# Modulated attention with relative positions, then a top-two expert layer

A Trainium2 kernel in raw Bass, and a series of changes to it. Each change is traced through the code, then its result is given.

The kernel normalises and modulates the tokens, runs multi-head attention with a clipped relative-position table, then routes every token to two of eight experts and adds the gated result. Each engine has its own instruction stream, and semaphores with counted increments order them. The main loop takes 16 batch items by 8 head pairs, with projections and routing steps slotted in through `M_SLOTS` and `X_SLOTS`. A closing sequence finishes the last items through `M_LAST` and `X_LAST` while the first expert jobs already run as `parts`, eight to a job. The tensor engine fills PSUM banks and `area`, the vector and scalar engines take the results out, and GpSimd normalises and scatters rows.

## The inputs

The reference program's inputs, by name, type and shape:

~~~text
L0_attn_q: float32 [16, 256, 128]
L0_attn_Wq: float32 [128, 128]
L0_attn_bq: float32 [128]
L0_attn_Wk: float32 [128, 128]
L0_attn_bk: float32 [128]
L0_attn_Wv: float32 [128, 128]
L0_attn_bv: float32 [128]
L0_attn_Wo: float32 [128, 128]
L0_attn_bo: float32 [128]
L0_attn_rel_table: float32 [129, 8]
L0_ffn_rw1: float32 [128, 512]
L0_ffn_rb1: float32 [512]
L0_ffn_rw2: float32 [512, 8]
L0_ffn_rb2: float32 [8]
L0_ffn_w1: float32 [8, 128, 512]
L0_ffn_b1: float32 [8, 512]
L0_ffn_w2: float32 [8, 512, 128]
L0_ffn_b2: float32 [8, 128]
L0_c: float32 [16, 128]
L0_wmod: float32 [128, 768]
~~~

## The kernel

This version passes the check below. Parts that the changes do not touch are left out, as marked.

~~~python
import concourse.bass as bass
from concourse import mybir
from contextlib import ExitStack
B, S, E = 16, 256, 128
H, D = 16, 8
REL = 64
HID, EXP = 512, 8
EPS = 1e-5
TT = B * S // 128
JB = S // 128
FP = mybir.dt.float32
FR = mybir.dt.float32r
U32 = mybir.dt.uint32
ALU = mybir.AluOpType
ACT = mybir.ActivationFunctionType
AX = mybir.AxisListType
def rep(ap, axis, n):
    shape = list(ap.shape)
    shape.insert(axis, n)
    return ap.unsqueeze(axis).broadcast_to(shape)
HG = H // 4
PAIRS = H // 2
STEPS = B * PAIRS
AHEAD = 6
SLOTS = 8
STAGES = 4
RINGS = 4
RW = 3 * REL
PITCH = 320
BASES = (2 * REL - 1, 0)
COLS = (0, S - RW)
FIRST = slice(0, 4)
REST = slice(4, TT)
LATE = B - 2
SENDS = {b: (b - 5,) for b in range(5, B - 1)}
SENDS[B - 1] = B - 6, B - 5
START = 7
M_SLOTS = ((("q23", 1),), (("k01", 1),), (("k23", 1),), (("logits", -3), ("v", 1)),
           (("y", -1), ("nh", 2)), (("u01", -2),), (("u23", -2),), (("q01", 2),))
X_SLOTS = ((), (("rank", -4),), (("turn", -2),), (("tally", 1 - B),), (("rows", -3),), (("back", -2),), (("t", -1),), ())
W_SLOTS = ((2, (1,)), (3, (0,)), (3, (1,)), None, (0, (0, 1)), (1, (0,)), (1, (1,)), (2, (0,)))
BY_ACT = ("y", "nh", "back")
M_LAST = (("logits", B - 3), ("y", B - 1), ("u01", B - 2), ("u23", B - 2), ("logits", B - 2), ("u01", B - 1),
          ("u23", B - 1), ("logits", B - 1))
X_LAST = (("turn", B - 2), ("rows", B - 3), ("t", B - 1), ("back", B - 2), ("turn", B - 1), ("rank", B - 3),
          ("rows", B - 2), ("back", B - 1), ("rows", B - 1), ("rank", B - 1))
M_OF, X_OF = {}, {}
M_DONE, X_DONE = {}, {}
M_FULL, X_FULL, M_TAKEN, X_TAKEN = {}, {}, {}, {}
def list_jobs(of, done, slots, last, filled, taken):
    full = dve = act = 0
    for b in range(B):
        for p in range(PAIRS):
            jobs = [(name, b + shift) for name, shift in slots[p]
                    if 0 <= b + shift < B and (name != "rank" or (b + shift) % 2)
                    and (name != "tally" or b == B - 1)]
            done[b, p] = full, dve, act
# ... lines 58 to 71 left out
list_jobs(M_OF, M_DONE, M_SLOTS, M_LAST, M_FULL, M_TAKEN)
list_jobs(X_OF, X_DONE, X_SLOTS, X_LAST, X_FULL, X_TAKEN)
def so_far(done, b, p):
    n = PAIRS * b + p + 1
    at = n // PAIRS, n % PAIRS
    return done[at] if at in done else done["end"]
CT = 512
CHUNKS = B * S // CT
CK = CT // 128
EARLY = slice(0, 2 * CK)
LATER = slice(2 * CK, TT)
HK = HID // 128
TOKENS = B * S
ET = 384
EK = ET // 128
MOST = -(-TOKENS // ET)
AREA = TOKENS + ET
ROW = E + 1
JOBS = (2 * TOKENS + EXP * (ET - 1)) // ET
UNUSED = EXP * AREA
KNOWN = 12
FULL = -(-(2 * S * KNOWN - EXP * (ET - 1)) // ET)
HELD = 10
PARTS = 2 * HK
DEEP = 4
AHEAD_PARTS = PARTS * (FULL - 1) + 1
SOONER = 34
NO_ROW = 2 * TOKENS
def program(nc, q, Wq, bq, Wk, bk, Wv, bv, Wo, bo, rel, rw1, rb1, rw2, rb2, w1, b1, w2, b2, c,
            wmod, out):
    x_v = q.rearrange("b (n p) e -> p (b n) e", p=128)
    out_v = out.rearrange("b (n p) e -> p (b n) e", p=128)
    with ExitStack() as ctx:
        def sb(name, shape, dt=FP):
            return ctx.enter_context(nc.sbuf_tensor(name, shape, dt))
        X = sb("X", [128, TT, E])
        ident = sb("ident", [128, 128])
        modT = sb("modT", [128, 6, B])
        mv = sb("mv", [128, TT, 2])
        rstd = sb("rstd", [128, TT])
        rw1_s = sb("rw1_s", [128, HID])
        rw2_s = sb("rw2_s", [128, HK, 128])
        rb1T = sb("rb1T", [128, HK])
        rb2T = sb("rb2T", [128, 1])
        b1T = sb("b1T", [128, EXP, HK])
        b2T = sb("b2T", [128, EXP])
        rows = sb("rows", [128, 2, RINGS, 2, ROW])
        slot_u = sb("slot_u", [128, 2, TT], U32)
        earlier = sb("earlier", [128, TT + 1, EXP])
        ones = sb("ones", [128, 128])
        p2 = sb("p2", [128, TT])
        firstrow = sb("firstrow", [128, JOBS], U32)
        expert = sb("expert", [128, JOBS], U32)
        fill = sb("fill", [128, EK, ROW])
        slots_d = nc.dram_tensor("slots_d", (UNUSED + ET, ROW), FP, kind="Internal").ap()
        filled = ctx.enter_context(nc.semaphore("filled"))
        sent = [ctx.enter_context(nc.semaphore(f"sent{k}")) for k in range(RINGS)]
        ahead = [(rw1_s[:], rw1),
                 (rw2_s[:, :, 0:EXP], rw2.rearrange("(k p) e -> p k e", p=128)),
                 (rb1T[:], rb1.rearrange("(k p) -> p k", p=128)),
                 (rb2T[0:EXP, :], rb2.rearrange("(e a) -> e a", a=1)),
                 (b1T[:], b1.rearrange("x (k p) -> p x k", p=128)),
                 (b2T[:], b2.rearrange("x p -> p x"))]
        pairs_d = nc.dram_tensor("pairs_d", (EXP, 2, 128, 2, HID), FP, kind="Internal").ap()
        block = ctx.enter_context(nc.Block(no_gpsimd_drain=True))
        def sm(name):
            return ctx.enter_context(nc.semaphore(name))
        planned = sm("planned")
        attention(nc, block, sm, planned, x_v, X, ident, modT, mv, rstd, Wq, bq, Wk, bk, Wv, bv, Wo, bo, rel, c, wmod,
                  ahead, rw1_s, rb1T, rw2_s, rb2T, w1, w2, pairs_d, rows, slot_u, earlier, ones,
                  slots_d, sent, p2, firstrow, expert, fill, filled, b1T, b2T, out_v)
# ... lines 143 to 145 left out
def shifted(b, p, n):
    return b + (p + n) // PAIRS, (p + n) % PAIRS
def before(b, p):
    return shifted(b, p, -1)
def attention(nc, block, sm, planned, x_v, X, ident, modT, mv, rstd, Wq, bq, Wk, bk, Wv, bv, Wo, bo, rel, c, wmod,
# ... lines 151 to 153 left out
    with ctx:
        def t(name, shape, dt=FP):
            return ctx.enter_context(nc.sbuf_tensor(name, shape, dt))
        dist_d = nc.dram_tensor("dist_d", (SLOTS, 2, 2, 128, PITCH), FP, kind="Internal").ap()
# ... lines 158 to 240 left out
        def early(name, shape, dt=FP):
            return attention_tiles.enter_context(nc.sbuf_tensor(name, shape, dt))
# ... lines 243 to 248 left out
        NS = early("NS", [128, 2, 2, 2, S])
        P = early("P", [128, 2, 2, 2, S])
        V = early("V", [128, 2, JB, HG, 4, HG, D])
        PT = early("PT", [128, 2, 4, 2 * S])
        attention_tiles.close()
        results_d = nc.dram_tensor("results_d", (2 * TOKENS, E), FP, kind="Internal").ap()
        with ExitStack() as weight_tiles:
            wUp = weight_tiles.enter_context(nc.sbuf_tensor("wUp", [128, DEEP, 2, HID], FR))
            wDown = weight_tiles.enter_context(nc.sbuf_tensor("wDown", [128, DEEP, 2, HID], FR))
# ... lines 258 to 262 left out
        F = t("F", [128, HK, ET])
        yE = t("yE", [128, 2, ET])
        FH = t("FH", [128, 2, HK, ET], FR)
        FL = t("FL", [128, 2, HK, ET], FR)
# ... lines 267 to 270 left out
        def pt(name, shape):
            return ctx.enter_context(nc.psum_tensor(name, shape, FP))
# ... lines 273 to 323 left out
        def of_tile(engine, j):
            return engine.value_load(expert[0:1, j:j + 1], min_val=0, max_val=EXP - 1)
        def arrivals(j):
            return 16 * (j // DEEP) + 16
# ... lines 328 to 330 left out
        W_DMAS = 1 + 4 + 4 + 1
        def pad(engine, experts):
            engine.wait_ge(table, 1)
            for x in experts:
                n = engine.value_load(cnt_u[0:1, x:x + 1], min_val=0, max_val=TOKENS)
                engine.dma_start(slots_d[bass.ds(n + AREA * x, ET), :].rearrange("(p k) e -> p k e", p=128),
                                 fill[:]).then_inc(filled, 16)
# ... lines 338 to 451 left out
        def _(pool):
# ... lines 453 to 461 left out
            def then(i):
                i.then_inc(pool_link, 1)
                links["n"] += 1
                pool.wait_ge(pool_link, links["n"])
            def stack(b, par, i):
# ... lines 467 to 472 left out
                pool.tensor_tensor(dst[:, par, at, :], xqk[:, i, :, :], part[:].bitcast(FP), ALU.subtract)\
                    .then_inc(stack_done, 1)
            def normalise(b):
                at = slice(2 * b, 2 * b + 2)
                then(pool.tensor_tensor(nrm[:], X[:, at, :], mv[:, at, 0:1].broadcast_to([128, 2, E]), ALU.subtract))
                pool.tensor_tensor(nrm[:], nrm[:], rep(rstd[:, at], 2, E), ALU.mult).then_inc(nrm_done, 1)
            def split_piece(n):
                pool.wait_ge(raw_in, 16 * n + 16)
# ... lines 481 to 513 left out
            def widen(b):
                pool.wait_ge(linv_done, b + 1)
                past(pool, ctx_full, b)
                pool.tensor_copy(linvD[:].rearrange("p q a g d -> p (q a g) d"),
                                 rep(linv[:].rearrange("p q a g -> p (q a g)"), 2, D)).then_inc(linv_wide, 1)
            def normalise_again(r):
                at = slice(2 * r, 2 * r + 2)
                pool.wait_ge(measured, 2 * r + 2)
                past(pool, x_full, X_FULL["turn", r - 1] if r > 0 else 0)
                then(pool.tensor_scalar(var2[:], mv2[:, :, 1], EPS, None, ALU.add))
                then(pool.tensor_tensor(rstd2[:], var2[:], power[:], ALU.pow))
                then(pool.tensor_tensor(tmp2[:], rstd2[:], rstd2[:], ALU.mult))
                then(pool.tensor_tensor(tmp2[:], tmp2[:], var2[:], ALU.mult))
                then(pool.tensor_scalar(tmp2[:], tmp2[:], -0.5, 1.5, ALU.mult, ALU.add))
                then(pool.tensor_tensor(rstd2[:], rstd2[:], tmp2[:], ALU.mult))
                then(pool.tensor_tensor(n2[:], X[:, at, :], mv2[:, :, 0:1].broadcast_to([128, 2, E]), ALU.subtract))
                pool.tensor_tensor(n2[:], n2[:], rep(rstd2[:], 2, E), ALU.mult).then_inc(norm2_done, 1)
            def mix(r, half):
                pool.wait_ge(squashed, 2 * r + half + 1)
                at = slice(2 * half, 2 * half + 2)
                pool.tensor_tensor(th[:, at, :], z[:, at, :], th[:, at, :], ALU.mult).then_inc(mix_done, 1)
            def fill_rows(r):
                pool.wait_ge(x_act, X_TAKEN["back", r][1])
                pool.tensor_copy(rows[:, 1, r % RINGS, :, 0:E], rows[:, 0, r % RINGS, :, 0:E])
                pool.tensor_copy(rows[:, :, r % RINGS, :, E:ROW].rearrange("p j k a -> p j (k a)"),
                                 token[:, :, 2 * r:2 * r + 2]).then_inc(moved, 1)
            def send(r):
                pool.wait_ge(slotted, r // 2 + 1)
                pool.wait_ge(moved, r + 1)
                for j in range(2):
                    for k in range(2):
                        n = 2 * r + k
                        pool.indirect_dma_start(
                            out=slots_d,
                            out_offset=bass.IndirectOffsetOnAxis(ap=slot_u[:, j, n:n + 1], axis=0),
                            in_=rows[:, j, r % RINGS, k, :], in_offset=None).then_inc(sent[r % RINGS], 16)
            def send_result(j):
                pool.wait_ge(y_rows, j + 1)
# ... lines 552 to 557 left out
            for b in range(B):
# ... lines 559 to 574 left out
                if b < B - 2:
# ... lines 576 to 578 left out
                    else:
                        pool.wait_ge(m_full, so_far(M_DONE, b - 1, 4)[0])
                    normalise(b + 2)
                if live:
                    pool.wait_ge(m_dve, so_far(M_DONE, b, 1)[1])
                    stack(b + 1, (b + 1) % 2, 2)
                for r in SENDS.get(b, ()):
                    send(r)
                if live:
                    pool.wait_ge(m_dve, so_far(M_DONE, b, 2)[1])
                    stack(b + 1, (b + 1) % 2, 3)
                split_piece(b)
                if b > 1:
                    fill_rows(b - 2)
                if b > 1:
                    mix(b - 2, 0)
            normalise_again(B - 2)
            widen(B - 1)
            mix(B - 3, 1)
            normalise_again(B - 1)
            fill_rows(B - 2)
            send(B - 4)
            send(B - 3)
            fill_rows(B - 1)
            send(B - 2)
            send(B - 1)
            for j in range(JOBS):
                send_result(j)
            for c in range(CHUNKS):
                at = slice(CK * c, CK * c + CK)
                pool.wait_ge(gated, c + 1)
                pool.tensor_tensor(y2[:, at, :], y2[:, at, :], X[:, at, :], ALU.add).then_inc(added, 1)
        @block.scalar
        def _(act):
# ... lines 613 to 630 left out
            for n, at in enumerate((FIRST, REST)):
                act.wait_ge(var_done, n + 1)
                act.activation(rstd[:, at], mv[:, at, 1], ACT.Sqrt).then_inc(sqrt_done, 1)
            def exps(b, p):
                s = PAIRS * b + p
# ... lines 636 to 645 left out
            def gather(b, p):
                s = PAIRS * b + p
                for h in range(2):
                    act.wait_ge(turned, 2 * s + h + 1)
                    if p % 2 == 0 and h == 0:
                        past(act, values_done, HG * b + p // 2 - 1)
                    act.activation(PT[:, (p // 2) % 2, 2 * (p % 2) + h, :], psT[:, h, :], ACT.Copy)\
                        .then_inc(pt_done, 1)
            def take(name, b, bank):
                if name == "nh":
                    i = act.activation(hT[:], bank[:, S:2 * S], ACT.Identity, scale=modT[:, 1, b:b + 1],
                                       bias=modT[:, 0, b:b + 1])
                else:
                    i = act.activation(yT[:], bank[:, 0:S], ACT.Identity, scale=modT[:, 2, b:b + 1],
                                       bias=gabo[:, b:b + 1])
                i.then_inc(m_act, 1)
            def squash(r, half):
                act.wait_ge(m_dve, M_TAKEN[("u01", "u23")[half], r][0])
                at = slice(2 * half, 2 * half + 2)
                act.activation(th[:, at, :], z[:, at, :], ACT.Tanh, scale=0.5).then_inc(squashed, 1)
            def sums(b):
                act.wait_ge(ctx_full, b + 1)
                past(act, ctx_done, b)
                act.activation(lrow[:], psO[:, S:2 * S], ACT.Copy).then_inc(lrow_done, 1)
            def back(r, src):
                past(act, sent[r % RINGS], 64 * (r // RINGS))
                act.activation(rows[:, 0, r % RINGS, :, 0:E], src, ACT.Copy).then_inc(x_act, 1)
            def step(b, p):
                at = before(b, p)
# ... lines 675 to 690 left out
            def split_x(j):
                act.wait_ge(x_turned, j + 1)
                past(act, up, HK * (j - 1))
                act.activation(xH[:, j % 2, :], psX[:, 0:ET], ACT.Copy).then_inc(x_high, 1)
# ... lines 695 to 721 left out
            def part(j, k):
# ... lines 723 to 733 left out
                elif k == HK + 1 and j >= 2:
                    rows_out(j - 2)
            def parts(first, last):
                for n in range(first, last):
                    part(n // PARTS, n % PARTS)
            for b in range(B):
                if b == 1:
                    act.wait_ge(taken, 3)
                for p in range(PAIRS):
                    step(b, p)
            gather(B - 1, PAIRS - 1)
            sums(B - 1)
            split_x(0)
            act.wait_ge(m_full, M_FULL["y", B - 1])
            take("y", B - 1, banks[1])
            parts(0, 2)
            squash(B - 2, 0)
            squash(B - 2, 1)
            parts(2, 8)
            act.wait_ge(x_full, X_FULL["back", B - 2])
            back(B - 2, area)
            parts(8, 14)
            squash(B - 1, 0)
            squash(B - 1, 1)
            act.wait_ge(x_full, X_FULL["back", B - 1])
            back(B - 1, area)
            parts(14, SOONER)
            pad(act, range(EXP // 2, EXP))
            parts(SOONER, AHEAD_PARTS)
            act.wait_ge(gates_turned, 1)
            act.activation(gbR[:], psM[0:B, 0:E], ACT.Copy).then_inc(gates_out, 1)
            parts(AHEAD_PARTS, PARTS * (JOBS + 2))
            act.wait_ge(probs, 1)
            act.activation(p2[:], p2[:], ACT.Exp).then_inc(probs, 1)
            act.wait_ge(probs, 5)
            for c in range(CHUNKS):
                weighted_part(c)
        @block.tensor
        def _(pe):
            pe.wait_ge(ident_done, 2)
            pe.wait_ge(rel_rows, 2)
            pe.transpose(psT[:, 0, 0:128], relR[:].rearrange("r a s d -> r (a s d)"), ident[:])
            pe.transpose(psT[:, 0, 128:129], relRb[:].rearrange("r a s d -> r (a s d)"),
                         ident[0:1, 0:1]).then_inc(rel_turned, 1)
            pe.wait_ge(c_done, 3)
# ... lines 779 to 786 left out
            for k in range(2):
                for g in range(HG):
                    mm = pe.transpose(psT[:, 1, HG * k + g:HG * k + g + 1],
                                      b_row[:, k, 4 * g:4 * g + 4, :, :].rearrange("r a s d -> r (a s d)"),
                                      ident[0:1, 0:1])
            mm.then_inc(b_full, 1)
            pe.wait_ge(weights_in, 16 * W_DMAS)
            pe.matmul(psD[:, 1, 511:512], WoD[:], bvT[:], start=True, stop=True).then_inc(bo_full, 1)
            def project(name, b, bank, half=0):
                if name == "nh":
                    pe.wait_ge(nrm_done, b + 1)
                    for k in range(2):
                        mm = pe.transpose(bank[:, S * half + 128 * k:S * half + 128 * k + 128], nrm[:, k, :], ident[:])
# ... lines 800 to 806 left out
                elif name in ("u01", "u23"):
                    pe.wait_ge(x_dve, X_TAKEN["turn", b][0])
                    if b == 0:
                        pe.wait_ge(halved, 1)
# ... lines 811 to 830 left out
            def extra(name, r, spare):
# ... lines 832 to 842 left out
                elif name == "tally":
                    pe.wait_ge(totalled, 1)
                    mm = pe.matmul(spare[:, 0, 0:EXP], ones[:], total[:], start=True, stop=True)
                elif name == "rows":
# ... lines 847 to 849 left out
                else:
                    m = r // 2
                    pe.wait_ge(choice, 9 * m + 9)
                    pe.matmul(spare[:, 0, 0:4 * EXP], lower[:], both[:].rearrange("p k e -> p (k e)"),
                              start=True, stop=False)
# ... lines 855 to 872 left out
            def scores(b, p, of=None, at_step=None):
# ... lines 874 to 894 left out
                if of:
                    mm.then_inc(dist_done, 1)
            def turn(b, p):
                s = PAIRS * b + p
                for h in range(2):
# ... lines 900 to 924 left out
            def spread_l(b):
                pe.wait_ge(linv_wide, b + 1)
                for q in range(2):
                    mm = pe.transpose(psO[:, S + 128 * q:S + 128 * q + 128],
                                      linvD[:, q, :, :, :].rearrange("p a g d -> p (a g d)"), ident[:])
                mm.then_inc(ctx_full, 1)
# ... lines 931 to 969 left out
            def turn_x(j):
                pe.wait_ge(x_in[j % DEEP], arrivals(j))
                past(pe, x_high, j)
                past(pe, x_low, j)
                past(pe, pt_done, 2 * STEPS if j == 0 else 0)
                for k in range(EK):
                    mm = pe.transpose(psX[:, 128 * k:128 * k + 128], x[:, j % DEEP, k, 0:E], ident[:])
                mm.then_inc(x_turned, 1)
# ... lines 978 to 1008 left out
            def part(j, k):
# ... lines 1010 to 1017 left out
                if 0 <= j - 1 < JOBS:
                    go_down(j - 1, k - HK)
            def parts(first, last):
                for n in range(first, last):
                    part(n // PARTS, n % PARTS)
            def closing(n):
                if n < 2:
                    past(pe, m_dve, M_DONE["end"][1])
                    past(pe, dist_out, STEPS)
                    past(pe, x_dve, X_DONE["end"][1])
                    past(pe, x_act, X_DONE["end"][2])
                else:
                    past(pe, m_dve, M_TAKEN[M_LAST[n - 2]][0])
                    past(pe, m_act, M_TAKEN[M_LAST[n - 2]][1])
                project(*M_LAST[n], banks[n % 2]).then_inc(m_full, 1)
            def closing_extra(n):
                dve_done, act_done = X_TAKEN[X_LAST[n - 1]] if n else X_DONE["end"][1:]
                past(pe, dist_out, STEPS)
                past(pe, x_dve, dve_done)
                past(pe, x_act, act_done)
                extra(*X_LAST[n], area)
            for b in range(B):
                for p in range(PAIRS):
                    step(b, p)
            turn(B - 1, PAIRS - 1)
            weigh(B - 1, 2, (1,))
            closing_extra(0)
            weigh(B - 1, 3, (0, 1))
            closing(0)
            spread_l(B - 1)
            turn_x(0)
            closing(1)
            closing_extra(1)
            closing(2)
            parts(0, 2)
            closing(3)
            closing_extra(2)
            parts(2, 8)
            closing_extra(3)
            parts(8, 10)
            closing(4)
            closing_extra(4)
            parts(10, 12)
            closing_extra(5)
            parts(12, 13)
            closing(5)
            closing(6)
            closing_extra(6)
            parts(13, 16)
            closing_extra(7)
            parts(16, 20)
            closing(7)
            parts(20, 24)
            closing_extra(8)
            parts(24, 28)
            closing_extra(9)
            parts(28, SOONER)
            pe.wait_ge(totalled, 2)
            pe.matmul(psM[:, 0:EXP], ones[:], total[:], start=True, stop=True).then_inc(counted, 1)
            parts(SOONER, AHEAD_PARTS)
            pe.wait_ge(planned, 2)
            pe.transpose(psM[0:B, 0:E], modT[:, 5, :], ident[:]).then_inc(gates_turned, 1)
            parts(AHEAD_PARTS, PARTS * (JOBS + 2))
            pe.wait_ge(gates_out, 1)
            pe.wait_ge(silu, HK * JOBS)
            pe.wait_ge(y_biased, JOBS)
            for b in range(B):
                mm = pe.matmul(gate(b, 1)[:, 0, :], ident[0:B, b:b + 1].broadcast_to([B, 128]), gbR[:],
                               start=True, stop=True)
# ... lines 1087 to 1089 left out
        def _(dve):
            linked = {"n": 0}
            def then(i):
                i.then_inc(link, 1)
                linked["n"] += 1
                dve.wait_ge(link, linked["n"])
# ... lines 1096 to 1113 left out
            dve.wait_ge(rel_turned, 1)
            then(dve.tensor_copy(relT[:], psT[:, 0, 0:2 * REL + 1]))
            last = 2 * REL
            dve.tensor_scalar(Tf[:, 0, REL - 1:RW], relT[:], relT[:, last:last + 1], -1.0,
                              ALU.subtract, ALU.mult)
            then(dve.tensor_scalar(Tf[:, 1, 0:last + 1], relT[:], relT[:, 0:1], -1.0,
                                   ALU.subtract, ALU.mult))
            dve.tensor_copy(Tf[:, 0, 0:REL - 1], Tf[:, 0, REL - 1:REL].broadcast_to([128, REL - 1]))
            then(dve.tensor_copy(Tf[:, 1, last + 1:RW],
                                 Tf[:, 1, last:last + 1].broadcast_to([128, RW - last - 1])))
            dve.wait_ge(x_first, 16)
            statistics(then, dve, X, mv, stats, FIRST)
            dve.tensor_scalar(mv[:, FIRST, 1], mv[:, FIRST, 1], EPS, None, ALU.add).then_inc(var_done, 1)
            then(dve.tensor_scalar(Tm[:], Tf[:], lowK[:, 0:1], None, ALU.mult))
            dve.tensor_tensor(Tst[:], Tf[:], Tm[:].bitcast(FP), ALU.subtract).then_inc(table_done, 1)
            dve.wait_ge(mod_full, 1)
            then(dve.tensor_copy(modT[:].rearrange("p k b -> p (k b)"), psS[:, 1, 0:6 * B]))
            then(dve.tensor_scalar(modT[:, 1, :], modT[:, 1, :], 1.0, None, ALU.add))
            dve.wait_ge(b_full, 1)
            then(dve.tensor_copy(bqk[:], psT[:, 1, 0:2 * HG]))
            dve.wait_ge(var_done, 1)
            dve.wait_ge(sqrt_done, 1)
            inverse(then, dve, rstd, mv, tmp, FIRST)
            for k in range(2):
                i = dve.tensor_scalar(nrm[:, k, :], X[:, k, :], mv[:, k, 0:1], rstd[:, k:k + 1],
                                      ALU.subtract, ALU.mult)
            i.then_inc(nrm_done, 1)
            def take(name, b, bank, half=0):
                src = bank[:, S * half:S * half + S]
                if name == "nh":
                    i = dve.tensor_scalar(hT[:], src, modT[:, 1, b:b + 1], modT[:, 0, b:b + 1],
                                          ALU.mult, ALU.add)
                elif name == "v":
                    past(dve, values_done, HG * (b - 1))
                    for g in range(HG):
                        i = dve.tensor_copy(V[:, b % 2, :, g, :, g, :],
                                            src.rearrange("p (k g a d) -> p k g a d", k=JB, g=HG, d=D)[:, :, g, :, :])
                elif name in ("u01", "u23"):
                    at = slice(2 * ("u01", "u23").index(name), 2 * ("u01", "u23").index(name) + 2)
                    i = dve.tensor_tensor(z[:, at, :], bank[:].rearrange("p (k s) -> p k s", k=2),
                                          rep(rb1T[:, at], 2, S), ALU.add)
                elif name == "logits":
                    i = dve.tensor_scalar(logitT[:], src, rb2T[:, 0:1], None, ALU.add)
                else:
                    n = ("q01", "q23", "k01", "k23").index(name)
                    past(dve, stack_done, 4 * (b - 1) + n + 1)
                    at = HG * (n // 2) + 2 * (n % 2)
                    i = dve.tensor_tensor(xqk[:, n, :, :], bank[:].rearrange("p (k s) -> p k s", k=2),
                                          rep(bqk[:, at:at + 2], 2, S), ALU.add)
                return i
            def first(name, n, b, bank):
                dve.wait_ge(job_full, n + 1)
                take(name, b, bank).then_inc(job_done, 1)
            def take_extra(name, r, spare):
                if name == "turn":
                    i = dve.tensor_scalar(h2T[:].rearrange("p (k s) -> p k s", k=2), spare,
                                          modT[:, 4, r:r + 1], modT[:, 3, r:r + 1], ALU.mult, ALU.add)
                elif name == "t":
                    i = dve.tensor_tensor(X[:, 2 * r:2 * r + 2, :], spare, X[:, 2 * r:2 * r + 2, :], ALU.add)
                elif name == "rank":
                    m = r // 2
                    dve.wait_ge(choice, 9 * m + 9)
                    i = dve.tensor_tensor(slot_c[:], chosen[:, :, 4 * m:4 * m + 4, :],
                                          rep(spare[:, 0, 0:4 * EXP].rearrange("p (k e) -> p k e", k=4), 1, 2),
# ... lines 1178 to 1183 left out
                                          AX.X, ALU.add)
                i.then_inc(x_dve, 1)
            def put_out(n, bank):
                p = n % PAIRS
                dve.wait_ge(dist_done, n + 1)
                if n >= STAGES:
                    dve.wait_ge(written[(n - STAGES) % SLOTS], 16 * ((n - STAGES) // SLOTS) + 16)
                dve.tensor_copy(stage[:, p % STAGES, :, :, :],
                                bank[:, :, 0:2 * RW].rearrange("p h (q c) -> p h q c", q=2)).then_inc(dist_out, 1)
            def moments(first, last):
                for n in range(first, last):
                    i = dve.bn_stats(stats[:, n, :], X[:, n, :])
                return i
            def gates():
                then(dve.tensor_scalar(modT[:, 4, :], modT[:, 4, :], 1.0, None, ALU.add))
                for k in (2, 5):
                    then(dve.tensor_scalar(gabo[:], modT[:, k, :], 0.0, 2.0, ALU.is_ge, ALU.mult))
                    then(dve.tensor_scalar(gabo[:], gabo[:], -1.0, None, ALU.add))
                    then(dve.tensor_tensor(modT[:, k, :], modT[:, k, :], gabo[:], ALU.mult))
                    then(dve.scalar_tensor_tensor(out=modT[:, k, :], in0=modT[:, k, :], scalar=0.25,
                                                  in1=gabo[:], op0=ALU.max, op1=ALU.mult))
                dve.wait_ge(taken, 2)
                dve.tensor_scalar(gabo[:], modT[:, 2, :], bo2[:, 0:1], None, ALU.mult).then_inc(taken, 1)
            for n, name in enumerate(("nh", "q01", "q23", "k01", "k23")):
                first(name, n, 0, (psM, psO)[n % 2])
# ... lines 1209 to 1216 left out
            for n in range(AHEAD):
                put_out(n, (psD, psS)[n % 2])
            then(moments(18, TT))
            for n in range(REST.start, TT):
                i = dve.bn_aggr(mv[:, n, :], stats[:, n, :])
            then(i)
            dve.tensor_scalar(mv[:, REST, 1], mv[:, REST, 1], EPS, None, ALU.add).then_inc(var_done, 1)
            dve.wait_ge(v_zero, 1)
            dve.wait_ge(bias_zero, 2)
# ... lines 1226 to 1241 left out
            def context(b):
                dve.wait_ge(lrow_done, b + 1)
                if b > 0:
                    dve.wait_ge(m_full, M_FULL["y", b - 1])
                dve.tensor_tensor(ctxT[:], psO[:, 0:S], lrow[:], ALU.mult).then_inc(ctx_done, 1)
# ... lines 1247 to 1254 left out
            def mix(r, half):
                dve.wait_ge(squashed, 2 * r + half + 1)
                at = slice(2 * half, 2 * half + 2)
                dve.tensor_tensor(th[:, at, :], z[:, at, :], th[:, at, :], ALU.mult).then_inc(mix_late, 1)
            def choose(m, n):
                dve.wait_ge(choice, 9 * m + n)
                at = slice(4 * m, 4 * m + 4)
                if n == 0:
                    dve.wait_ge(x_dve, X_TAKEN["rows", 2 * m + 1][0])
                    i = dve.tensor_tensor(ahead_of[:], rep(logit[:, at, :], 2, EXP), rep(logit[:, at, :], 3, EXP),
                                          ALU.subtract)
                elif n == 1:
                    i = dve.tensor_tensor(ahead_of[:], ahead_of[:], rep(least[:], 1, 4), ALU.is_ge)
                elif n == 2:
                    i = dve.tensor_reduce(place[:], ahead_of[:], AX.X, ALU.add)
                elif n == 3:
                    i = dve.tensor_scalar(both[:], place[:], 2.0, None, ALU.is_lt)
                elif n == 4:
                    i = dve.tensor_tensor(chosen[:, :, at, :], rep(place[:], 1, 2),
                                          rep(rep(places[:], 2, 4), 3, EXP), ALU.is_equal)
                else:
                    k = n - 5
                    i = dve.tensor_tensor(earlier[:, 4 * m + k + 1, :], earlier[:, 4 * m + k, :], both[:, k, :],
                                          ALU.add)
                i.then_inc(choice, 1)
            def moments_again(r):
                dve.wait_ge(x_dve, X_TAKEN["t", r][0])
                past(dve, norm2_done, r)
                for k in range(2):
                    i = dve.bn_stats(stats2[:, k, :], X[:, 2 * r + k, :])
                i.then_inc(measured, 1)
            def variance(r):
                dve.wait_ge(measured, 2 * r + 1)
                for k in range(2):
                    i = dve.bn_aggr(mv2[:, k, :], stats2[:, k, :])
                i.then_inc(measured, 1)
            def slots(m, n):
                if n == 0:
                    dve.wait_ge(x_dve, X_TAKEN["rank", 2 * m + 1][0])
                    dve.tensor_reduce(slot_f[:], slot_c[:], AX.X, ALU.add).then_inc(slot_link, 1)
                else:
                    dve.wait_ge(slot_link, m + 1)
                    dve.tensor_copy(slot_u[:, :, 4 * m:4 * m + 4], slot_f[:]).then_inc(slotted, 1)
# ... lines 1298 to 1345 left out
            def split_x(j):
                dve.wait_ge(x_high, j + 1)
                past(dve, up, HK * (j - 1))
                dve.tensor_copy(row_u[:, j, :], x[:, j % DEEP, :, E:ROW].rearrange("p k a -> p (k a)"))\
                    .then_inc(rows_known, 1)
                dve.tensor_tensor(xL[:, j % 2, :], psX[:, 0:ET], xH[:, j % 2, :].bitcast(FP), ALU.subtract)\
                    .then_inc(x_low, 1)
# ... lines 1353 to 1364 left out
            def part(j, k):
                if k == 0 and j >= 2:
                    add_bias(j - 2)
                if 0 < k <= HK and j < JOBS:
                    split_f(j, k - 1)
                    if k == 1 and j + 1 < JOBS:
                        split_x(j + 1)
            def parts(first, last):
                for n in range(first, last):
                    part(n // PARTS, n % PARTS)
            def take_closing(n):
                name, r = M_LAST[n]
                dve.wait_ge(m_full, M_FULL[name, r])
                take(name, r, banks[n % 2]).then_inc(m_dve, 1)
            def take_closing_extra(n):
                name, r = X_LAST[n]
                dve.wait_ge(x_full, X_FULL[name, r])
                take_extra(name, r, area)
# ... lines 1383 to 1395 left out
            def plan_full(n):
# ... lines 1397 to 1403 left out
                elif n == 2:
                    then(dve.tensor_tensor(first_f[:, at], jobno[:, at], first_f[:, at], ALU.subtract))
                    place_jobs(at)
                    dve.tensor_copy(expert[:, at], ex[:, at])
                    dve.tensor_copy(firstrow[:, at], first_f[:, at]).then_inc(planned, 1)
                else:
                    dve.memset(used[:, EXP:EXP + 1], 0.0)
                    then(dve.tensor_tensor(cum[:], cum[:], whole[:], ALU.subtract))
                    then(dve.tensor_scalar(cum[:], cum[:], -1.0, float(FULL), ALU.mult, ALU.add))
                    then(dve.scalar_tensor_tensor(out=used[:, 0:EXP], in0=cum[:], scalar=0.0, in1=whole[:],
                                                  op0=ALU.max, op1=ALU.min))
            def plan_rest():
                at, n = slice(FULL, JOBS), JOBS - FULL
                dve.wait_ge(counted, 1)
                dve.tensor_copy(cnt_u[:], psM[:, 0:EXP]).then_inc(table, 1)
                then(dve.tensor_copy(cnt[:], psM[:, 0:EXP]))
                then(dve.tensor_tensor(more[:], rep(cnt[:], 2, MOST), steps[:], ALU.is_gt))
                then(dve.tensor_reduce(ntile[:], more[:], AX.X, ALU.add))
                dve.tensor_tensor(whole[:], ntile[:], used[:, 1:EXP + 1], ALU.subtract)
                then(dve.tensor_tensor(ntile[:], ntile[:], used[:, 0:EXP], ALU.subtract))
                jobs(at, ntile, whole[:])
                then(dve.scalar_tensor_tensor(out=first_f[:, 0:n], in0=jobno[:, 0:n], scalar=used[:, 0:1],
                                              in1=first_f[:, 0:n], op0=ALU.add, op1=ALU.subtract))
                place_jobs(at)
                dve.tensor_scalar(ex[:, 0:n], ex[:, 0:n], float(EXP - 1), None, ALU.min)
                then(dve.tensor_scalar(first_f[:, 0:n], first_f[:, 0:n], float(UNUSED), None, ALU.min))
                dve.tensor_copy(expert[:, at], ex[:, 0:n])
                dve.tensor_copy(firstrow[:, at], first_f[:, 0:n]).then_inc(planned, 1)
            for b in range(B):
                for p in range(PAIRS):
                    step(b, p)
                    if (b, p) == (B - 1, 1):
                        dve.wait_ge(choice, 9 * KNOWN // 2)
                        dve.tensor_tensor(total[:], earlier[:, 2 * KNOWN, :], earlier[:, 0, :], ALU.subtract)\
                            .then_inc(totalled, 1)
                    elif b == B - 1 and p >= 4:
                        plan_full(p - 4)
            inverses(B - 1)
            take_closing_extra(0)
            take_closing(0)
            context(B - 1)
            split_x(0)
            take_closing_extra(1)
            take_closing(2)
            take_closing(3)
            take_closing_extra(2)
            moments_again(B - 1)
            variance(B - 1)
            parts(0, 2)
            mix(B - 2, 0)
            mix(B - 2, 1)
            for n in range(9):
                choose(B // 2 - 2, n)
            take_closing(4)
            take_closing_extra(4)
            parts(2, 5)
            take_closing_extra(5)
            slots(B // 2 - 2, 0)
            slots(B // 2 - 2, 1)
            parts(5, 10)
            take_closing(5)
            take_closing(6)
            take_closing_extra(6)
            parts(10, 12)
            mix(B - 1, 0)
            mix(B - 1, 1)
            parts(12, 13)
            take_closing(7)
            parts(13, 18)
            take_closing_extra(8)
            for n in range(9):
                choose(B // 2 - 1, n)
            dve.wait_ge(choice, 9 * B // 2)
            dve.tensor_tensor(total[:], earlier[:, TT, :], earlier[:, 0, :], ALU.subtract).then_inc(totalled, 1)
            parts(18, 20)
            take_closing_extra(9)
            slots(B // 2 - 1, 0)
            slots(B // 2 - 1, 1)
            parts(20, SOONER)
            plan_rest()
            parts(SOONER, PARTS * (JOBS + 2))
            then(dve.tensor_tensor(vals[:], chosen[:], rep(logit[:], 1, 2), ALU.mult))
            then(dve.tensor_reduce(v12[:], vals[:], AX.X, ALU.add))
            dve.tensor_tensor(p2[:], v12[:, 1, :], v12[:, 0, :], ALU.subtract).then_inc(probs, 1)
            dve.wait_ge(probs, 2)
            dve.tensor_scalar(p1[:], p2[:], 1.0, None, ALU.add).then_inc(probs, 1)
            dve.wait_ge(probs, 3)
            dve.reciprocal(p1[:], p1[:]).then_inc(probs, 1)
            dve.wait_ge(probs, 4)
            dve.tensor_tensor(p2[:], p2[:], p1[:], ALU.mult).then_inc(probs, 1)
            dve.wait_ge(probs, 5)
            for c in range(CHUNKS):
# ... lines 1496 to 1506 left out
                dve.tensor_tensor(yb, yb, rep(gate(2 * c, 2), 2, 2), ALU.mult).then_inc(gated, 1)
def statistics(then, dve, X, mv, stats, tiles):
    for n in range(tiles.start, tiles.stop):
        i = dve.bn_stats(stats[:, n, :], X[:, n, :])
# ... lines 1511 to 1513 left out
    then(i)
def inverse(then, dve, rstd, mv, tmp, tiles):
    then(dve.reciprocal(rstd[:, tiles], rstd[:, tiles]))
    newton(then, dve, rstd[:, tiles], mv[:, tiles, 1], tmp[:, tiles])
# ... lines 1518 to 1522 left out
_INS = ['L0_attn_q', 'L0_attn_Wq', 'L0_attn_bq', 'L0_attn_Wk', 'L0_attn_bk', 'L0_attn_Wv',
# ... lines 1524 to 1526 left out
_OUTS = [((16, 256, 128), 'float32')]
def kernel(**inputs):
# ... lines 1529 to 1534 left out
    for name in _INS:
        a = _np.ascontiguousarray(inputs[name])
        arrays[f"in_{name}_dram"] = a
        args.append(nc.dram_tensor(f"in_{name}_dram", a.shape, _mybir.dt.from_np(a.dtype), kind="ExternalInput").ap())
    for i, (shape, dtype) in enumerate(_OUTS):
        dt = _mybir.dt.from_np(_np.dtype(dtype))
        args.append(nc.dram_tensor(f"out_{i}_dram", shape, dt, kind="ExternalOutput").ap())
# ... lines 1542 to 1545 left out
~~~

## The check

Each version is built for the chip and then run in the instruction-level simulator with its race detector on. The run must end, and the outputs must be finite and agree with the reference within bounds. A version can fail by a data race (a PSUM bank conflict among them), a semaphore race, a deadlock, NaN or inf, wrong values, a read of memory that it has not written, or a refusal by the build. The simulator fills memory that was never written with NaN and refuses most reads of bytes that still belong to an earlier tile.

## Change 1, to the kernel above

~~~diff
--- before.py
+++ after.py
@@ -42,7 +42,7 @@
 BY_ACT = ("y", "nh", "back")
 M_LAST = (("logits", B - 3), ("y", B - 1), ("u01", B - 2), ("u23", B - 2), ("logits", B - 2), ("u01", B - 1),
           ("u23", B - 1), ("logits", B - 1))
-X_LAST = (("turn", B - 2), ("rows", B - 3), ("t", B - 1), ("back", B - 2), ("turn", B - 1), ("rank", B - 3),
+X_LAST = (("turn", B - 2), ("rows", B - 3), ("t", B - 1), ("back", B - 2), ("rank", B - 3), ("turn", B - 1),
           ("rows", B - 2), ("back", B - 1), ("rows", B - 1), ("rank", B - 1))
 M_OF, X_OF = {}, {}
 M_DONE, X_DONE = {}, {}
@@ -95,7 +95,7 @@
 PARTS = 2 * HK
 DEEP = 4
 AHEAD_PARTS = PARTS * (FULL - 1) + 1
-SOONER = 34
+SOONER = PARTS + 21
 NO_ROW = 2 * TOKENS
 def program(nc, q, Wq, bq, Wk, bk, Wv, bv, Wo, bo, rel, rw1, rb1, rw2, rb2, w1, b1, w2, b2, c,
             wmod, out):
@@ -595,8 +595,8 @@
             normalise_again(B - 2)
             widen(B - 1)
             mix(B - 3, 1)
+            fill_rows(B - 2)
             normalise_again(B - 1)
-            fill_rows(B - 2)
             send(B - 4)
             send(B - 3)
             fill_rows(B - 1)
@@ -744,20 +744,26 @@
             gather(B - 1, PAIRS - 1)
             sums(B - 1)
             split_x(0)
+            parts(0, 2)
             act.wait_ge(m_full, M_FULL["y", B - 1])
             take("y", B - 1, banks[1])
-            parts(0, 2)
+            parts(2, 3)
+            parts(3, 4)
             squash(B - 2, 0)
             squash(B - 2, 1)
-            parts(2, 8)
             act.wait_ge(x_full, X_FULL["back", B - 2])
             back(B - 2, area)
-            parts(8, 14)
+            parts(4, 10)
+            parts(10, 12)
             squash(B - 1, 0)
             squash(B - 1, 1)
+            parts(12, 16)
             act.wait_ge(x_full, X_FULL["back", B - 1])
             back(B - 1, area)
-            parts(14, SOONER)
+            parts(16, 17)
+            parts(17, 18)
+            parts(18, 21)
+            parts(21, SOONER)
             pad(act, range(EXP // 2, EXP))
             parts(SOONER, AHEAD_PARTS)
             act.wait_ge(gates_turned, 1)
@@ -1414,6 +1420,8 @@
                                                   op0=ALU.max, op1=ALU.min))
             def plan_rest():
                 at, n = slice(FULL, JOBS), JOBS - FULL
+                dve.wait_ge(choice, 9 * B // 2)
+                dve.tensor_tensor(total[:], earlier[:, TT, :], earlier[:, 0, :], ALU.subtract).then_inc(totalled, 1)
                 dve.wait_ge(counted, 1)
                 dve.tensor_copy(cnt_u[:], psM[:, 0:EXP]).then_inc(table, 1)
                 then(dve.tensor_copy(cnt[:], psM[:, 0:EXP]))
@@ -1443,43 +1451,43 @@
             take_closing(0)
             context(B - 1)
             split_x(0)
+            parts(0, 2)
             take_closing_extra(1)
+            parts(2, 3)
             take_closing(2)
             take_closing(3)
             take_closing_extra(2)
             moments_again(B - 1)
             variance(B - 1)
-            parts(0, 2)
+            parts(3, 4)
             mix(B - 2, 0)
             mix(B - 2, 1)
             for n in range(9):
                 choose(B // 2 - 2, n)
+            parts(4, 10)
             take_closing(4)
             take_closing_extra(4)
-            parts(2, 5)
-            take_closing_extra(5)
             slots(B // 2 - 2, 0)
             slots(B // 2 - 2, 1)
-            parts(5, 10)
+            parts(10, 12)
+            take_closing_extra(5)
+            take_closing_extra(6)
             take_closing(5)
             take_closing(6)
-            take_closing_extra(6)
-            parts(10, 12)
+            parts(12, 16)
             mix(B - 1, 0)
             mix(B - 1, 1)
-            parts(12, 13)
+            parts(16, 17)
             take_closing(7)
-            parts(13, 18)
             take_closing_extra(8)
+            parts(17, 18)
             for n in range(9):
                 choose(B // 2 - 1, n)
-            dve.wait_ge(choice, 9 * B // 2)
-            dve.tensor_tensor(total[:], earlier[:, TT, :], earlier[:, 0, :], ALU.subtract).then_inc(totalled, 1)
-            parts(18, 20)
+            parts(18, 21)
             take_closing_extra(9)
             slots(B // 2 - 1, 0)
             slots(B // 2 - 1, 1)
-            parts(20, SOONER)
+            parts(21, SOONER)
             plan_rest()
             parts(SOONER, PARTS * (JOBS + 2))
             then(dve.tensor_tensor(vals[:], chosen[:], rep(logit[:], 1, 2), ALU.mult))
~~~

The change swaps two entries of `X_LAST`, lowers `SOONER`, moves the final `total` into `plan_rest`, and reorders closing work on the scalar, vector and GpSimd engines. Two things are to be checked: whether the tensor engine's unchanged sequence and the new orders form no cycle of waits, and whether `total` is written once, after the last `choice`, before the matmul that waits for `totalled` at 2.

From n = 2 `closing(n)` waits for take n - 2 of `M_LAST`, and `closing_extra(n)` for take n - 1 of `X_LAST`; both sides count from the lists, so the swap moves both. Ahead of tensor parts 0 and 1 stand waits for take 0 of each list, made before the vector engine's new `parts(0, 2)`. `closing(3)` needs `y`, which the scalar engine takes after parts 0 and 1, already issued. `rank` of B - 3 needs `choice` at 63, raised by `choose` before `take_closing(4)`. `closing(5)` and `closing(6)` need takes 3 and 4, so `take_closing_extra(6)` may precede their takes. `fill_rows(B - 2)` needs `back`, fourth in `X_LAST`; `normalise_again(B - 1)` behind it serves `turn`, sixth. Of the vector parts now ahead of a take, those up to 9 before `take_closing(4)`, 11 before `take_closing_extra(5)`, 16 before `take_closing(7)` and 20 before `take_closing_extra(9)` are issued by the tensor engine ahead of the product that is taken. No wait points back.

`total` keeps two writes: step `(B - 1, 1)` brings `totalled` to 1, and `plan_rest`, after `choice` at 8 * 9 = 72, brings it to 2. With `SOONER` at 29 both engines get there after their part 28, and the vector engine waits for `counted` only below its write. The final `total` is written once, before the matmul.

Verdict: it passes the check.

Result: the version passed the check.

## Change 2, to the kernel above

~~~diff
--- before.py
+++ after.py
@@ -1129,15 +1129,18 @@
             dve.wait_ge(mod_full, 1)
             then(dve.tensor_copy(modT[:].rearrange("p k b -> p (k b)"), psS[:, 1, 0:6 * B]))
             then(dve.tensor_scalar(modT[:, 1, :], modT[:, 1, :], 1.0, None, ALU.add))
-            dve.wait_ge(b_full, 1)
-            then(dve.tensor_copy(bqk[:], psT[:, 1, 0:2 * HG]))
             dve.wait_ge(var_done, 1)
             dve.wait_ge(sqrt_done, 1)
             inverse(then, dve, rstd, mv, tmp, FIRST)
-            for k in range(2):
-                i = dve.tensor_scalar(nrm[:, k, :], X[:, k, :], mv[:, k, 0:1], rstd[:, k:k + 1],
-                                      ALU.subtract, ALU.mult)
-            i.then_inc(nrm_done, 1)
+            def normalise(b):
+                for k in range(2):
+                    n = 2 * b + k
+                    i = dve.tensor_scalar(nrm[:, k, :], X[:, n, :], mv[:, n, 0:1], rstd[:, n:n + 1],
+                                          ALU.subtract, ALU.mult)
+                i.then_inc(nrm_done, 1)
+            normalise(0)
+            dve.wait_ge(b_full, 1)
+            then(dve.tensor_copy(bqk[:], psT[:, 1, 0:2 * HG]))
             def take(name, b, bank, half=0):
                 src = bank[:, S * half:S * half + S]
                 if name == "nh":
@@ -1193,6 +1196,10 @@
             def moments(first, last):
                 for n in range(first, last):
                     i = dve.bn_stats(stats[:, n, :], X[:, n, :])
+                return i
+            def spreads(at):
+                for n in range(at.start, at.stop):
+                    i = dve.bn_aggr(mv[:, n, :], stats[:, n, :])
                 return i
             def gates():
                 then(dve.tensor_scalar(modT[:, 4, :], modT[:, 4, :], 1.0, None, ALU.add))
~~~

On the vector engine the first normalisation becomes a function called ahead of the copy into `bqk`, and an uncalled helper `spreads` is added. Two things are to be checked: whether `psT[:, 1, 0:2 * HG]` still holds the transposed biases when the later copy reads it, and whether `bqk` is complete before `take` first reads it, now that `nrm_done` is raised earlier.

The tensor engine transposes the biases into `psT[:, 1, ...]`, raises `b_full`, writes `psD` for `bo_full`, and only then waits for `nrm_done` in `project`. So `b_full` does not depend on the normalisation, and waiting for it later closes no circle. `psT` is next used by `turn`, whose output `gather` copies into `PT`. The weights it transposes need the queries and keys of item 0, and these pass through the vector engine's `first(name, n, 0, (psM, psO)[n % 2])`, which stands below the copy on the same engine. The biases are still in `psT` when the copy reads them.

`take` reads `bqk` in its last branch, first for `q01`. The copy is wrapped in `then`, which raises `link` and makes the vector engine wait for that count, so `bqk` is complete before any `first` call. The printed wait on `nrm_done` is the one ahead of the `nh` transposes in `project`, and taking `nh` uses `modT`. `normalise(0)` reads tiles 0 and 1 and raises `nrm_done` once, on its second instruction. `spreads` is never called.

Verdict: it passes the check.

Result: the version passed the check.

## Change 3, on top of change 1

~~~diff
--- before.py
+++ after.py
@@ -1052,32 +1052,32 @@
             closing(0)
             spread_l(B - 1)
             turn_x(0)
+            parts(0, 2)
             closing(1)
             closing_extra(1)
+            parts(2, 3)
             closing(2)
-            parts(0, 2)
             closing(3)
             closing_extra(2)
-            parts(2, 8)
+            parts(3, 4)
             closing_extra(3)
-            parts(8, 10)
+            parts(4, 10)
             closing(4)
             closing_extra(4)
             parts(10, 12)
             closing_extra(5)
-            parts(12, 13)
+            closing_extra(6)
             closing(5)
             closing(6)
-            closing_extra(6)
-            parts(13, 16)
+            parts(12, 16)
             closing_extra(7)
-            parts(16, 20)
+            parts(16, 17)
             closing(7)
-            parts(20, 24)
             closing_extra(8)
-            parts(24, 28)
+            parts(17, 18)
+            parts(18, 21)
             closing_extra(9)
-            parts(28, SOONER)
+            parts(21, SOONER)
             pe.wait_ge(totalled, 2)
             pe.matmul(psM[:, 0:EXP], ones[:], total[:], start=True, stop=True).then_inc(counted, 1)
             parts(SOONER, AHEAD_PARTS)
@@ -1459,7 +1459,7 @@
             take_closing_extra(2)
             moments_again(B - 1)
             variance(B - 1)
-            parts(3, 4)
+            parts(0, 2)
             mix(B - 2, 0)
             mix(B - 2, 1)
             for n in range(9):
~~~

The change reorders the tensor engine's `parts`, `closing` and `closing_extra` calls, and replaces the vector engine's `parts(3, 4)` after `variance(B - 1)` with `parts(0, 2)`. Two things are to be checked: whether the vector engine still runs every part exactly once, so that `split_f`, `split_x`, `x_low` and `rows_known` keep their counts, and whether the new tensor order forms no cycle of waits with the other engines.

The version it starts from already runs `parts(0, 2)` after the vector engine's `split_x(0)`, and `parts(2, 3)` after that. With the new call, part 1 runs twice and part 3 never: `split_f(0, 0)` and `split_x(1)` are repeated and `split_f(0, 2)` is lost, which `go_down(0, ...)` would meet only from part 12. The first `split_x(1)` brings `x_low` to 2. With `x_high` at 2, that satisfies both `past` waits of `turn_x(2)`, which writes `psX`. The repeated `split_x(1)` waits for `x_high` at 2 as well, long reached, and reads `psX` again into `xL[:, 1, :]`.

`psX` shares `psT`, which is why `turn_x(0)` waits for `pt_done`. No wait puts the repeated read before the transposes of `turn_x(2)` or after them. The Trainium skill's page "PSUM — Partial Sum Buffer" says a tensor write and a vector read of one bank and quadrant at once collide, with wrong data read.

The new tensor order matches the vector engine's takes, with extras 5 and 6 ahead of `closing(5)`. The fault is the race on `psT`.

Verdict: it fails with a data race.

Result: the version failed with a data race.

~~~text
PsumBankConflict: PSUM bank conflict (core 0): DVE READ(psT) and the earlier PE WRITE(psT) both use PSUM bank 4, partitions 0-31, and nothing orders them: the earlier instruction is PE instruction #3150 and engine DVE is only synchronized with PE instructions through #3136. Two engines may not access one 2048-byte PSUM bank within the same 32-partition quadrant at the same time, reads included and whether or not their bytes overlap (here partitions 0-127 on PE and 0-127 on DVE): the bank is one single-ported RAM per partition and the hardware does not arbitrate. On trn2 the NEFF runs to completion and NRT reports TRAINIUM_NC_ERROR_TYPE_PSUM_COLLISION (NRT_EXEC_COMPLETED_WITH_ERR, code 1004), a colliding read can return corrupted data and a colliding Activation or DVE write is mostly dropped; measured for every pairing of a PE write, an Activation read or write and a DVE read or write in one block, clean across quadrants and across banks. Order the two with a semaphore wait, or put them on different banks. (neuron-cc's scheduler fences such pairs, in a pass concourse does not run; Tile serializes the accesses to each PSUM bank.)
[cut]
~~~
